# A change to a kernel

A Trainium2 kernel in raw Bass. Each change is traced through the code before it is run; then its result is given, and at the end why.

## The inputs

From the reference program:

~~~python
kernel_name = 'mk_gnn_preln_d4_gnn_r32_cd4fd2'
~~~

The reference program's inputs, by name, type and shape:

~~~text
x: float32 [3125, 64]
src: int32 [53125]
dst: int32 [53125]
edge_attr_64: float32 [53125, 64]
edge_weight: float32 [53125]
L1_gnn_W: float32 [64, 64]
L1_gnn_b: float32 [64]
L2_gnn_W_self: float32 [64, 64]
L2_gnn_W_neigh: float32 [64, 64]
L3_gnn_msg_W1: float32 [192, 128]
L3_gnn_msg_b1: float32 [128]
L3_gnn_msg_W2: float32 [128, 64]
L3_gnn_msg_b2: float32 [64]
L3_gnn_node_W1: float32 [128, 128]
L3_gnn_node_b1: float32 [128]
L3_gnn_node_W2: float32 [128, 64]
L3_gnn_node_b2: float32 [64]
L3_gnn_ln_scale: float32 [64]
L3_gnn_ln_offset: float32 [64]
~~~

## The kernel

This version passes the check below. Parts that the changes do not touch are left out, as marked.

~~~python
from contextlib import ExitStack
import concourse.bass as bass
from concourse import mybir
F32 = mybir.dt.float32
F16 = mybir.dt.float16
BF16 = mybir.dt.bfloat16
I32 = mybir.dt.int32
ALU = mybir.AluOpType
ACT = mybir.ActivationFunctionType
AX = mybir.AxisListType
N = 3125
E = 53125
D = 64
HID = 128
P = 128
NC = -(-N // P)
NPAD = NC * P
LASTN = N - (NC - 1) * P
T = -(-E // P)
FULL = E // P
TAIL = E - FULL * P
G = 4
Q = 4
IT = T // (G * Q)
ROUNDS = -(-NC // 4)
LAST_GROUP = T // G - 1
LAST_EDGES = E - LAST_GROUP * G * P
EPS = 1e-5
W = 128
assert T == G * Q * IT
B = 16
NB = -(-N // B)
WIDE = NB * B
KB = 4
BC = P // B
LASTB = NB - (NC - 1) * BC
KC, KG = 20, 5
THR = 208
def build(nc, x, src, dst, edge_attr, edge_weight, w1, b1, w2s, w2n, mw1, mb1, mw2, mb2,
          nw1, nb1, nw2, nb2, ln_scale, ln_offset, out):
    with ExitStack() as ctx:
        def sb(name, shape, dt=F32):
            return ctx.enter_context(nc.sbuf_tensor(name, shape, dt))
        def sem(name):
            return ctx.enter_context(nc.semaphore(name))
        table = nc.dram_tensor("table", [NPAD, D], F32, kind="Internal").ap()
        pr_table = nc.dram_tensor("pr_table", [NPAD + W, HID], F32, kind="Internal").ap()
        drel_flat = nc.dram_tensor("drel_flat", [T * P], F32, kind="Internal").ap()
        A = sb("A", [P, NC, WIDE], BF16)
        a_words = A[:, :, :].rearrange("p s d -> p (s d)").bitcast(F32)
        carved = {"prep": 0, "l3": 0}
        def carve(phase, n):
            at = carved[phase]
            carved[phase] = at + n
            assert at + n <= NC * WIDE // 2
            return a_words[:, at:at + n]
# ... lines 57 to 68 left out
        first_row = sb("first_row", [1, THR], I32)
        ident = sb("ident", [P, P])
        iota_row = sb("iota_row", [P, P])
        iota_p = sb("iota_p", [P, 1])
        iota_l = sb("iota_l", [P, P], F16)
        iota_r = sb("iota_r", [P, NC * B], F16)
        block_key = sb("block_key", [P, NC * BC])
        chunk_start = sb("chunk_start", [P, NC])
        ones = sb("ones", [P, 1])
        ones_row = sb("ones_row", [1, P])
        neg_half = sb("neg_half", [P, NC])
        w1_sb = sb("w1_sb", [D, D])
        w2_cat = sb("w2_cat", [D, 2 * D])
        w2_t = sb("w2_t", [2 * D, D])
        mw1_r = sb("mw1_r", [D, HID])
        b1_bc = sb("b1_bc", [P, D])
        xs = sb("xs", [P, NC, D])
        cur = sb("cur", [P, NC, D])
        pair = sb("pair", [P, NC * 2 * D])
        acc_mem = sb("acc_mem", [P, NPAD + W])
# ... lines 89 to 92 left out
        dinv0 = sb("dinv0", [P, NC])
        dinv0sq = sb("dinv0sq", [P, NC])
        dinv1 = sb("dinv1", [P, NC])
        rdeg = sb("rdeg", [P, NC])
        idx = sb("idx", [P, Q, G], I32)
        key_r, key_l, dst_c = (pair[:, k * 4 * P:(k + 1) * 4 * P] for k in range(3))
        total = pair[:, NC * D:2 * NC * D].rearrange("p (c d) -> p c d", d=D)
        hop = pair[:, 0:NC * D].rearrange("p (c d) -> p c d", d=D)
        rows1 = pair[:, 0:Q * G * D].rearrange("p (q j d) -> p q j d", q=Q, j=G)
        onehot1 = pair[:, Q * G * D:Q * G * (D + W)].rearrange("p (q j w) -> p q j w", q=Q, j=G)
        turn1 = pair[0:D, Q * G * (D + W):Q * G * (D + W) + P]
        h_nb = pair[:, :].rearrange("p (c d) -> p c d", d=2 * D)
        hs = h_nb[:, :, 0:D]
        nb = h_nb[:, :, D:2 * D]
        acc_h = acc_mem[:, :].bitcast(BF16)
        hot_r = acc_h[:, 0:2 * KB * NC * B].rearrange("p (b k v) -> p b k v", b=2, k=KB)
        hot_l = acc_h[:, 2 * KB * NC * B:2 * KB * (NC * B + P)].rearrange("p (b k v) -> p b k v", b=2, k=KB)
        w_parts = acc_h[:, 2 * KB * (NC * B + P):2 * KB * (NC * B + P) + 4 * P * 4].rearrange("p (t v) -> p t v", v=4)
        x_parts = acc_h[:, 0:NC * 3 * D].rearrange("p (s k d) -> p s k d", k=3, d=D)
        ln_tmp = acc_mem[:, 0:NC * D].rearrange("p (c d) -> p c d", d=D)
        acc_t = acc_mem[0:D, :]
        cur_h = cur[:, :, :].rearrange("p c d -> p (c d)").bitcast(BF16)
        hot_d = cur_h[:, 0:KG * 4 * P].rearrange("p (g k v) -> p g k v", g=KG, k=4)
        chunk_dst = cur[:, :, :].rearrange("p c d -> p (c d)")[:, KG * 2 * P:KG * 2 * P + KC]
        X = carve("l3", Q * G * 2 * D).rearrange("p (q j d) -> p q j d", q=Q, j=G)
        onehot3 = carve("l3", Q * G * W).rearrange("p (q j w) -> p q j w", q=Q, j=G)
        onehot_t = carve("l3", Q * G * P).rearrange("p (q e) -> p q e", q=Q)
        drel_bc = carve("l3", Q * G * P).rearrange("p (q e) -> p q e", q=Q)
        prw = carve("l3", Q * G * HID).rearrange("p (q j h) -> p q j h", q=Q, j=G)
        x_t = carve("l3", 2 * G * P).rearrange("p (r e) -> p r e", r=2)
# ... lines 123 to 140 left out
        big = ctx.enter_context(nc.psum_tensor("big", [P, 4, 512], F32))
        seg = ctx.enter_context(nc.psum_tensor("seg", [P, 4, 512], F32))
        big_nodes = big[:, :, :].rearrange("p a b -> p (a b)")[:, 0:NC * D].rearrange("p (c d) -> p c d", d=D)
# ... lines 144 to 147 left out
        drel_stored = sem("drel_stored")
        hots_ready = [sem(f"hots_ready{b}") for b in range(2)]
        block_built = [sem(f"block_built{b}") for b in range(2)]
        block_kept = [sem(f"block_kept{b}") for b in range(2)]
        hot_d_ready = [sem(f"hot_d_ready{g}") for g in range(KG)]
        hot_d_used = [sem(f"hot_d_used{g}") for g in range(KG)]
        chunk_dst_step = sem("chunk_dst_step")
        hop_done = [sem(f"hop_done{b}") for b in range(2)]
        hop_kept = [sem(f"hop_kept{b}") for b in range(2)]
        gathered = [sem(f"gathered{q}") for q in range(Q)]
        idx_ready = [sem(f"idx_ready{q}") for q in range(Q)]
        onehot_ready = [sem(f"onehot_ready{q}") for q in range(Q)]
        seg_done = [sem(f"seg_done{q}") for q in range(Q)]
        edges_loaded = [sem(f"edges_loaded{q}") for q in range(Q)]
        drel_loaded = [sem(f"drel_loaded{q}") for q in range(Q)]
# ... lines 163 to 171 left out
        dve_chain = sem("dve_chain")
        pool_chain = sem("pool_chain")
        table_ready, table_stored = sem("table_ready"), sem("table_stored")
        rstd_in, rstd_out = sem("rstd_in"), sem("rstd_out")
        waits_carried = sem("waits_carried")
        tail_loaded = sem("tail_loaded")
        events = {}
        def ev(name):
            if name not in events:
                events[name] = sem(name)
            return events[name]
        def load_nodes(eng, row, at, n, top):
            _, v = nc.values_load_multi_w_load_instructions(
                row[0:1, bass.ds(at, n)], engines=[eng.engine], min_val=0, max_val=top,
                skip_runtime_bounds_check_because="node or tile numbers, bounded where they were made")
            return v
        block = ctx.enter_context(nc.Block())
        @block.sync
        def _(sp):
# ... lines 191 to 198 left out
            sp.dma_start(base_row[:, 0:FULL], dst[0:FULL * P].rearrange("(a t e) -> a t e", a=1, e=P)[:, :, 0],
                         allow_slow_non_contiguous=True).then_inc(ld_base, 16)
            sp.dma_start(base_row[:, FULL:T], dst[FULL * P:FULL * P + 1].rearrange("(a t) -> a t", a=1)).then_inc(ld_base, 16)
            for a, b in ((w1_sb[:, :], w1), (w2_cat[:, 0:D], w2s), (w2_cat[:, D:2 * D], w2n),
# ... lines 203 to 208 left out
            sp.wait_ge(fills, 9)
            sp.dma_start(pr_table[NPAD:NPAD + W, :], ident[:, :]).then_inc(ev("pr_stored"), 16)
            sp.wait_ge(table_ready, 1)
            sp.dma_start(table.rearrange("(c p) d -> p c d", p=P), cur[:, :, :]).then_inc(table_stored, 16)
            sp.wait_ge(ev("adjacency_over"), 1)
            for a, b in ((mw1_se[0:D, :], mw1[0:D, :]), (mw1_se[D:2 * D, :], mw1[2 * D:3 * D, :]),
# ... lines 215 to 255 left out
        def _(pool):
            pool.memset(raw_dst[:, 3 * P:4 * P], 1000000).then_inc(pads, 1)
            pool.memset(raw_src[:, 3 * P:4 * P], 0).then_inc(pads, 1)
            pool.memset(raw_w[:, 3 * P:4 * P], 0.0).then_inc(pads, 1)
            pool.memset(xs[:, NC - 1, :], 0.0).then_inc(pads, 1)
            pool.memset(ident[:, :], 0.0).then_inc(pool_chain, 1)
            pool.wait_ge(pool_chain, 1)
            pool.affine_select(out=ident[:, :], in_=ident[:, :], compare_op=ALU.not_equal, fill=1.0,
                               base=0, pattern=[[-1, P]], channel_multiplier=1).then_inc(fills, 1)
            for tile, pattern, per_partition in (
                    (iota_row[:, :], [[1, P]], 0), (iota_p[:, :], [[1, 1]], 1), (iota_l[:, :], [[1, P]], 0),
                    (iota_r[:, :], [[1, NC * B]], 0), (block_key[:, :], [[P, NC * BC]], 0), (chunk_start[:, :], [[P, NC]], 0),
                    (starts, [[B, THR]], 0)):
                pool.iota(tile, pattern, base=0, channel_multiplier=per_partition,
                          allow_small_or_imprecise_dtypes=True).then_inc(fills, 1)
            pool.memset(ones[:, :], 1.0)
            pool.memset(neg_half[:, :], -0.5)
            pool.memset(ones_row[:, :], 1.0).then_inc(fills, 1)
            def powers(k):
                pool.wait_ge(rstd_in, k)
                pool.tensor_tensor(st_b[:, :], st_a[:, :], neg_half[:, :], ALU.pow).then_inc(rstd_out, 1)
            def gathers(g, rows):
                pool.wait_ge(table_stored, 16 * (g + 1))
                with pool.Fori(0, IT) as it:
                    for q in range(Q):
                        pool.wait_ge(idx_ready[q], g * IT + it + 1)
                        pool.wait_ge(seg_done[q], 1 + g * IT + it)
                        pool.sem_inc(waits_carried, 1)
                        for j in range(G):
                            pool.indirect_dma_start(
                                out=rows[:, q, j, 0:D], out_offset=None, in_=table,
                                in_offset=bass.IndirectOffsetOnAxis(ap=idx[:, q, j:j + 1], axis=0)).then_inc(gathered[q], 16)
            pool.wait_ge(fills, 9)
            powers(1)
            pool.wait_ge(ev("keys_ready"), 1)
            pool.wait_ge(ev("ranges_ready"), 1)
            def degree_hots(c):
                first = load_nodes(pool, first_row, c * BC, 1, T)[0]
                for g in range(KG):
                    pool.wait_ge(hot_d_used[g], 1 + c)
                pool.tensor_tensor(chunk_dst, dst_c[:, bass.ds(first, KC)], chunk_start[:, bass.ds(c, 1)].broadcast_to([P, KC]),
                                   ALU.subtract).then_inc(chunk_dst_step, 1)
                pool.wait_ge(chunk_dst_step, 1 + c)
                pool.sem_inc(waits_carried, 1)
                for g in range(KG):
                    for k in range(4):
                        op = pool.tensor_scalar(hot_d[:, g, k, :], iota_row[:, :], chunk_dst[:, 4 * g + k:4 * g + k + 1], None, ALU.is_equal)
                    op.then_inc(hot_d_ready[g], 1)
            with pool.Fori(0, NC) as c:
                degree_hots(c)
            powers(2)
            powers(3)
            powers(4)
            gathers(0, rows1)
            powers(5)
            powers(6)
            gathers(1, X)
            powers(7)
        def copy_idx(act, g, it, q):
            act.wait_ge(seg_done[q], 1 + g * IT + it)
            nc.scalar.copy(idx[:, q, :], src_i[:, bass.ds(it * (Q * G) + q * G, G)]).then_inc(idx_ready[q], 1)
        @block.scalar
        def _(act):
            for free in x_t_ready + hid_ready + msg_ready + block_kept:
                act.sem_inc(free, 1)
            act.wait_ge(ev("keys_ready"), 1)
            act.wait_ge(ev("ranges_ready"), 1)
            act.wait_ge(drel_stored, 32)
            def keep_blocks(c, blocks):
                for j in range(blocks):
                    b = j % 2
                    act.wait_ge(block_built[b], c * (BC // 2) + j // 2 + 2)
                    nc.scalar.copy(A[:, :, bass.ds(c * P + j * B, B)],
                                   big[:, b, 0:NC * B].rearrange("p (s d) -> p s d", d=B)).then_inc(block_kept[b], 1)
            with act.Fori(0, NC - 1) as c:
                keep_blocks(c, BC)
            keep_blocks(NC - 1, LASTB)
            for c in range(NC):
                act.wait_ge(ev("turn1_ps"), c + 1)
                nc.scalar.copy(turn1, seg[0:D, 0, 0:P]).then_inc(ev("turn1_ready"), 1)
            with act.Fori(0, IT) as it:
                for q in range(Q):
                    copy_idx(act, 0, it, q)
            for k in range(ROUNDS):
                n = min(4, NC - 4 * k) * P
                act.wait_ge(ev("turn2_ps"), k + 1)
                if k >= 2:
                    act.wait_ge(ev("turn2_used"), k - 1)
                nc.scalar.copy(turn2_ring[:, k % 2, 0:n], seg[:, k % 2, 0:n]).then_inc(ev("turn2_ready"), 1)
            for k in range(ROUNDS):
                n = min(4, NC - 4 * k) * P
                act.wait_ge(ev("h_ps"), k + 1)
                nc.scalar.copy(h_t[:, 4 * k * P:4 * k * P + n], seg[0:D, k % 4, 0:n]).then_inc(ev("h_t"), 1)
            for k in range(ROUNDS):
                chunks = min(4, NC - 4 * k)
                act.wait_ge(ev("pr_ps"), k + 1)
                nc.scalar.copy(pr_sb[:, 4 * k:4 * k + chunks, :],
                               big[:, k % 4, 0:chunks * HID].rearrange("p (c h) -> p c h", h=HID)).then_inc(ev("pr_copied"), 1)
            act.wait_ge(ev("pr_copied"), ROUNDS)
            act.sem_inc(ev("pr_ready"), 1)
            act.wait_ge(ld_l3, 15 * 16)
            with act.Fori(0, IT) as it:
                for q in range(Q):
                    copy_idx(act, 1, it, q)
                for s in range(Q + 2):
                    if s < Q:
                        r, k = s % 2, it * 2 + s // 2
                        act.wait_ge(transposed[r], k + 1)
                        act.wait_ge(hid_done[r], 1 + k)
                        nc.scalar.copy(x_t[:, r, :], big[:, r, :]).then_inc(x_t_ready[r], 1)
                    if 1 <= s <= Q:
                        r, k = (s - 1) % 2, it * 2 + (s - 1) // 2
                        act.wait_ge(hid_done[r], k + 2)
                        act.wait_ge(msg_done[r], 1 + k)
                        nc.scalar.activation(hid_t[:, r, :], big[:, 2 + r, :], ACT.Relu, bias=mb1_sb).then_inc(hid_ready[r], 1)
                    if s >= 2:
                        q = s - 2
# ... lines 373 to 387 left out
        def _(pe):
# ... lines 389 to 402 left out
            pe.wait_ge(ld_w, 16 * 5)
            nc.tensor.transpose(banks[7][:, 0:D], w2_cat[:, :], ident[0:D, 0:D]).then_inc(ev("w2_ps"), 1)
            pe.wait_ge(ev("keys_ready"), 1)
            pe.wait_ge(ev("ranges_ready"), 1)
            def blocks_and_degrees(c, blocks):
                first = load_nodes(pe, first_row, c * BC, 1, T)[0]
                degree_groups = 0
                for j in range(blocks):
                    b = j % 2
                    use = c * (BC // 2) + j // 2
                    pe.wait_ge(hots_ready[b], use + 1)
                    pe.wait_ge(block_kept[b], use + 1)
                    for k in range(KB):
                        op = nc.tensor.matmul(big[:, b, 0:NC * B], hot_l[:, b, k, :], hot_r[:, b, k, :], start=(k == 0), stop=(k == KB - 1))
                    op.then_inc(block_built[b], 1)
                    while degree_groups < (j + 1) * KG // blocks:
                        g = degree_groups
                        pe.wait_ge(hot_d_ready[g], c + 1)
                        for k in range(4):
                            t = 4 * g + k
                            op = nc.tensor.matmul(seg[:, 0, bass.ds(c * 4, 4)], hot_d[:, g, k, :], w_parts[:, bass.ds(first + t, 1), :],
                                                  start=(t == 0), stop=(t == KC - 1))
                        op.then_inc(hot_d_used[g], 1)
                        degree_groups += 1
            with pe.Fori(0, NC - 1) as c:
                blocks_and_degrees(c, BC)
            blocks_and_degrees(NC - 1, LASTB)
            for b in range(2):
                pe.wait_ge(block_kept[b], 1 + NB // 2)
            pe.sem_inc(ev("degrees_ps"), 1)
            def dense_sums(n):
                pe.wait_ge(ev("parts_ready"), n + 1)
                def chunk(c, b, use, wide=P):
                    pe.wait_ge(hop_kept[b], use)
                    for s in range(NC):
                        at = c * P
                        op = nc.tensor.matmul(seg[0:wide, 2 + b, 0:3 * D], A[:, s, bass.ds(at, wide)], x_parts[:, s, :, :],
                                              start=(s == 0), stop=(s == NC - 1))
                    op.then_inc(hop_done[b], 1)
                with pe.Fori(0, NC // 2) as i:
                    for b in range(2):
                        chunk(2 * i + b, b, 1 + n * (NC // 2 + 1 - b) + i)
                chunk(NC - 1, 0, 1 + n * (NC // 2 + 1) + NC // 2, wide=LASTB * B)
            for n in range(3):
                dense_sums(n)
            pe.wait_ge(ev("conv1_in"), 1)
            for c in range(NC):
                nc.tensor.transpose(seg[0:D, 0, 0:P], cur[:, c, :], ident[:, :]).then_inc(ev("turn1_ps"), 1)
                pe.wait_ge(ev("turn1_ready"), c + 1)
                nc.tensor.matmul(big_nodes[:, c, :], turn1, w1_sb[:, :], start=(c % 8 == 0), stop=True,
                                 skip_group_check=True).then_inc(ev("turn1_used"), 1)
                pe.wait_ge(ev("turn1_used"), c + 1)
            with pe.Fori(0, IT) as it:
# ... lines 456 to 544 left out
            for k in range(ROUNDS + 1):
                if k < ROUNDS:
# ... lines 547 to 550 left out
                    nc.tensor.matmul(seg[:, k % 4, 0:n], nw1_h, h_t[:, cols], start=True, stop=False)
                    nc.tensor.matmul(seg[:, k % 4, 0:n], nw1_a, acc_t[:, cols], start=False, stop=True).then_inc(ev("y1_ps"), 1)
                if k >= 1:
                    pe.wait_ge(ev("y1_ready"), k)
                    for c in range(4 * k - 4, min(4 * k, NC)):
                        op = nc.tensor.matmul(big_nodes[:, c, :], y1_t[:, (k - 1) % 2, (c % 4) * P:(c % 4 + 1) * P], nw2_sb,
                                              start=True, stop=True)
                    op.then_inc(ev("y1_used"), 1)
        @block.vector
        def _(dve):
            dve.sem_inc(acc_step, Q * G)
            for free in hop_kept:
                dve.sem_inc(free, 1)
            links = [0]
            pows = [0]
            def link(op):
                links[0] += 1
                op.then_inc(dve_chain, 1)
                dve.wait_ge(dve_chain, links[0])
            def per_node(v):
                return v[:, :].rearrange("p (c a) -> p c a", a=1).broadcast_to([P, NC, D])
            def per_feature(v):
                return v.rearrange("p (a d) -> p a d", a=1).broadcast_to([P, NC, D])
            def invsqrt():
                pows[0] += 1
                dve.wait_ge(rstd_out, pows[0])
            def normalize(dst_, src_, tmp=ln_tmp):
                link(dve.tensor_reduce(st_a[:, :], src_, AX.X, ALU.add))
                link(dve.tensor_scalar(st_c[:, :], st_a[:, :], 1.0 / D, None, ALU.mult))
                link(dve.tensor_tensor(dst_, src_, per_node(st_c), ALU.subtract))
                link(dve.tensor_tensor(tmp, dst_, dst_, ALU.mult))
                link(dve.tensor_reduce(st_c[:, :], tmp, AX.X, ALU.add))
                dve.tensor_scalar(st_a[:, :], st_c[:, :], 1.0 / D, EPS, ALU.mult, ALU.add).then_inc(rstd_in, 1)
                invsqrt()
                link(dve.tensor_tensor(dst_, dst_, per_node(st_b), ALU.mult))
            def pre_ln(h):
                normalize(h, xs[:, :, :])
                link(dve.tensor_scalar(h, h, 0.0, None, ALU.max))
            def split(value, parts, rest):
                link(dve.tensor_copy(parts(0), value))
                link(dve.tensor_tensor(rest, value, parts(0), ALU.subtract))
                link(dve.tensor_copy(parts(1), rest))
                link(dve.tensor_tensor(rest, rest, parts(1), ALU.subtract))
                link(dve.tensor_copy(parts(2), rest))
            def edge_pass(n, onehot, weighted=False, l3=False):
                with dve.Fori(0, IT) as it:
                    for q in range(Q):
# ... lines 598 to 607 left out
                        if l3:
                            dve.wait_ge(drel_loaded[q], (it + 1) * 16)
                            dve.tensor_scalar(onehot_t[:, q, :], drel_bc[:, q, :], iota_p[:, 0:1], None, ALU.is_equal).then_inc(onehot_t_ready[q], 1)
                    for q in range(Q):
                        base = it * (Q * G) + q * G
                        bank = q % 2 if l3 else q
                        nodes = load_nodes(dve, base_row, base, G, N - 1)
                        dve.wait_ge(seg_done[q], 2 + n * IT + it)
                        for j in range(G):
                            dve.wait_ge(acc_step, Q * G + n * T + base + j)
                            window = acc_t[:, bass.ds(nodes[j], W)]
                            dve.tensor_tensor(window, window, seg[0:D, bank, j * W:(j + 1) * W], ALU.add).then_inc(acc_step, 1)
            def dense_sums(n, out_):
                def chunk(c, b, use, wide=P):
                    dve.wait_ge(hop_done[b], use)
                    dve.tensor_reduce(out_[0:wide, bass.ds(c, 1), :], seg[0:wide, 2 + b, 0:3 * D].rearrange("p (a k d) -> p a d k", a=1, k=3),
                                      AX.X, ALU.add).then_inc(hop_kept[b], 1)
                with dve.Fori(0, NC // 2) as i:
                    for b in range(2):
                        chunk(2 * i + b, b, 1 + n * (NC // 2 + 1 - b) + i)
                chunk(NC - 1, 0, 1 + n * (NC // 2 + 1) + NC // 2, wide=LASTB * B)
                dve.wait_ge(hop_kept[0], 1 + (n + 1) * (NC // 2 + 1))
                dve.wait_ge(hop_kept[1], 1 + (n + 1) * (NC // 2))
            dve.wait_ge(ld_edges, 9 * 16)
            dve.wait_ge(fills, 9)
            dve.tensor_scalar(dst_hi, raw_dst, 4, 7, ALU.logical_shift_right, ALU.logical_shift_left)
            dve.tensor_scalar(dst_lo, raw_dst, B - 1, None, ALU.bitwise_and)
            dve.tensor_scalar(src_hi, raw_src, 7, 4, ALU.logical_shift_right, ALU.logical_shift_left)
            link(dve.tensor_scalar(src_lo, raw_src, P - 1, None, ALU.bitwise_and))
            link(dve.tensor_copy(dst_t, raw_dst))
            dve.sem_inc(ev("dst_t_ready"), 1)
            dve.tensor_tensor(key_r_t, src_hi, dst_lo, ALU.add).then_inc(ev("key_r_t_ready"), 1)
            dve.tensor_tensor(key_l_t, src_lo, dst_hi, ALU.add).then_inc(ev("key_l_t_ready"), 1)
            dve.tensor_tensor(drel_t.rearrange("p (c e) -> p c e", e=P), raw_dst.rearrange("p (c e) -> p c e", e=P),
                              raw_dst.rearrange("p (c e) -> p c e", e=P)[:, :, 0:1].broadcast_to([P, 4, P]), ALU.subtract).then_inc(ev("drel_t_ready"), 1)
            dve.tensor_copy(src_t, raw_src).then_inc(ev("src_t_ready"), 1)
            for c in range(4):
# ... lines 645 to 647 left out
            for b, t in enumerate((dst_c, key_r, key_l, drel[:, :], src_i[:, :], wcol[:, :])):
                link(dve.tensor_copy(t, banks[b]))
            link(dve.memset(w_parts, 1.0))
            split(wcol[:, :], lambda k: w_parts[:, :, 1 + k], w_res)
            dve.wait_ge(ev("w2_ps"), 1)
            link(dve.tensor_copy(w2_t[:, :], banks[7][:, 0:D]))
            dve.sem_inc(ev("keys_ready"), 3)
            dve.wait_ge(ev("counts_ps"), 1)
            link(dve.tensor_scalar(first_row[:, :], banks[6][0:1, 0:THR], 1.0, 0.0, ALU.subtract, ALU.max))
            dve.sem_inc(ev("ranges_ready"), 3)
            dve.wait_ge(ld_x, 32)
            dve.wait_ge(ld_base, 32)
            normalize(total, xs[:, :, :], tmp=scratch)
            link(dve.tensor_scalar(total, total, 0.0, None, ALU.max))
            def block_hots(c, blocks):
                firsts = load_nodes(dve, first_row, c * BC, blocks, T)
                for j in range(blocks):
                    b = j % 2
                    dve.wait_ge(block_built[b], c * (BC // 2) + j // 2 + 1)
                    for k in range(KB):
                        t = firsts[j] + k
                        dve.tensor_scalar(hot_r[:, b, k, :], iota_r[:, :], key_r[:, bass.ds(t, 1)], None, ALU.is_equal)
                        op = dve.tensor_scalar(hot_l[:, b, k, :], iota_l[:, :], block_key[:, bass.ds(c * BC + j, 1)],
                                               key_l[:, bass.ds(t, 1)], ALU.add, ALU.is_equal)
                    op.then_inc(hots_ready[b], 1)
            with dve.Fori(0, NC - 1) as c:
                block_hots(c, BC)
            block_hots(NC - 1, LASTB)
            dve.wait_ge(ev("degrees_ps"), 1)
            for g in range(KG):
                dve.wait_ge(hot_d_used[g], 1 + NC)
            link(dve.tensor_copy(deg[:, :, :], seg[:, 0, 0:4 * NC].rearrange("p (c a) -> p c a", a=4)))
            link(dve.tensor_scalar(rdeg[:, :], deg[:, :, 0], 1.0, None, ALU.max))
            dve.tensor_copy(st_a[:, :], rdeg[:, :]).then_inc(rstd_in, 1)
            link(dve.tensor_scalar(st_c[:, :], deg[:, :, 0], 0.0, None, ALU.is_gt))
            invsqrt()
# ... lines 684 to 688 left out
            link(dve.tensor_scalar(dinv1[:, :], deg[:, :, 1], 0.0, None, ALU.is_gt))
            link(dve.tensor_tensor(st_c[:, :], deg[:, :, 1], dinv1[:, :], ALU.mult))
            link(dve.tensor_tensor(st_c[:, :], st_c[:, :], dinv1[:, :], ALU.subtract))
            dve.tensor_scalar(st_a[:, :], st_c[:, :], 1.0, None, ALU.add).then_inc(rstd_in, 1)
            invsqrt()
            link(dve.tensor_tensor(dinv1[:, :], dinv1[:, :], st_b[:, :], ALU.mult))
            def split_features(value, rest):
                split(value, lambda k: x_parts[:, :, k, :], rest)
                dve.sem_inc(ev("parts_ready"), 1)
            link(dve.memset(hop[:, NC - 1, :], 0.0))
            link(dve.tensor_tensor(cur[:, :, :], total, per_node(dinv0), ALU.mult))
            for n in range(3):
                split_features(cur[:, :, :], hop)
                dense_sums(n, hop)
                link(dve.tensor_tensor(cur[:, :, :], hop, per_node(dinv0), ALU.mult))
                link(dve.tensor_tensor(total, total, cur[:, :, :], ALU.add))
                if n < 2:
                    link(dve.tensor_tensor(cur[:, :, :], hop, per_node(dinv0sq), ALU.mult))
            link(dve.tensor_scalar(total, total, 0.25, None, ALU.mult))
            link(dve.tensor_tensor(xs[:, :, :], xs[:, :, :], total, ALU.add))
            pre_ln(cur[:, :, :])
            link(dve.tensor_tensor(cur[:, :, :], cur[:, :, :], per_node(dinv1), ALU.mult))
            link(dve.memset(acc_t, 0.0))
            dve.sem_inc(table_ready, 1)
            dve.sem_inc(ev("conv1_in"), 1)
            edge_pass(0, onehot1, weighted=True)
            dve.wait_ge(ev("conv1_out"), 1)
            link(dve.tensor_tensor(hop, big_nodes, per_node(dinv1), ALU.mult))
            link(dve.tensor_tensor(hop, hop, per_feature(b1_bc[:, :]), ALU.add))
            link(dve.scalar_tensor_tensor(xs[:, :, :], hop, 0.0, xs[:, :, :], ALU.max, ALU.add))
            pre_ln(hs)
            dve.wait_ge(table_stored, 16)
            split_features(hs, cur[:, :, :])
            link(dve.memset(cur[:, NC - 1, :], 0.0))
            dense_sums(3, cur)
            link(dve.tensor_tensor(nb, cur[:, :, :], per_node(rdeg), ALU.mult))
            dve.sem_inc(ev("nb_ready"), 1)
            dve.wait_ge(ev("turn2_used"), ROUNDS)
            link(dve.tensor_tensor(xs[:, :, :], xs[:, :, :], big_nodes, ALU.add))
            dve.sem_inc(ev("adjacency_over"), 1)
            pre_ln(hs)
            link(dve.memset(acc_t, 0.0))
# ... lines 731 to 733 left out
            edge_pass(1, onehot3, l3=True)
            dve.wait_ge(ev("y1_used"), ROUNDS)
            dve.wait_ge(ld_l3, 15 * 16)
            link(dve.tensor_tensor(nb, big_nodes, per_feature(nb2_bc), ALU.add))
# ... lines 738 to 740 left out
            link(dve.tensor_tensor(hs, hs, cur[:, :, :], ALU.add))
            dve.tensor_tensor(xs[:, :, :], xs[:, :, :], hs, ALU.add).then_inc(ev("out_ready"), 1)
_INS = ['x', 'src', 'dst', 'edge_attr_64', 'edge_weight', 'L1_gnn_W', 'L1_gnn_b', 'L2_gnn_W_self', 'L2_gnn_W_neigh',
        'L3_gnn_msg_W1', 'L3_gnn_msg_b1', 'L3_gnn_msg_W2', 'L3_gnn_msg_b2', 'L3_gnn_node_W1', 'L3_gnn_node_b1',
        'L3_gnn_node_W2', 'L3_gnn_node_b2', 'L3_gnn_ln_scale', 'L3_gnn_ln_offset']
_OUTS = [((N, D), 'float32')]
def kernel(**inputs):
# ... lines 748 to 753 left out
    for name in _INS:
        a = _np.ascontiguousarray(inputs[name])
        arrays[f"in_{name}_dram"] = a
        args.append(nc.dram_tensor(f"in_{name}_dram", a.shape, _mybir.dt.from_np(a.dtype), kind="ExternalInput").ap())
    for i, (shape, dtype) in enumerate(_OUTS):
        dt = _mybir.dt.from_np(_np.dtype(dtype))
        args.append(nc.dram_tensor(f"out_{i}_dram", shape, dt, kind="ExternalOutput").ap())
# ... lines 761 to 765 left out
~~~

## The check

Each version is built for the chip and then run in the instruction-level simulator with its race detector on. The run must end, and the outputs must be finite and agree with the reference within bounds. A version can fail by a data race, a semaphore race, a deadlock, NaN or inf, wrong values, a read of memory that it has not written, or a refusal by the build. The simulator fills memory that was never written with NaN and refuses most reads of bytes that still belong to an earlier tile.

## Change 1, to the kernel above

~~~diff
--- before.py
+++ after.py
@@ -35,6 +35,7 @@
 BC = P // B
 LASTB = NB - (NC - 1) * BC
 KC, KG = 20, 5
+LOW = 2048.0
 THR = 208
 def build(nc, x, src, dst, edge_attr, edge_weight, w1, b1, w2s, w2n, mw1, mb1, mw2, mb2,
           nw1, nb1, nw2, nb2, ln_scale, ln_offset, out):
@@ -46,7 +47,7 @@
         table = nc.dram_tensor("table", [NPAD, D], F32, kind="Internal").ap()
         pr_table = nc.dram_tensor("pr_table", [NPAD + W, HID], F32, kind="Internal").ap()
         drel_flat = nc.dram_tensor("drel_flat", [T * P], F32, kind="Internal").ap()
-        A = sb("A", [P, NC, WIDE], BF16)
+        A = sb("A", [P, NC, WIDE], F16)
         a_words = A[:, :, :].rearrange("p s d -> p (s d)").bitcast(F32)
         carved = {"prep": 0, "l3": 0}
         def carve(phase, n):
@@ -77,6 +78,7 @@
         ones = sb("ones", [P, 1])
         ones_row = sb("ones_row", [1, P])
         neg_half = sb("neg_half", [P, NC])
+        join = sb("join", [P, D])
         w1_sb = sb("w1_sb", [D, D])
         w2_cat = sb("w2_cat", [D, 2 * D])
         w2_t = sb("w2_t", [2 * D, D])
@@ -104,16 +106,17 @@
         h_nb = pair[:, :].rearrange("p (c d) -> p c d", d=2 * D)
         hs = h_nb[:, :, 0:D]
         nb = h_nb[:, :, D:2 * D]
-        acc_h = acc_mem[:, :].bitcast(BF16)
+        acc_h = acc_mem[:, :].bitcast(F16)
         hot_r = acc_h[:, 0:2 * KB * NC * B].rearrange("p (b k v) -> p b k v", b=2, k=KB)
         hot_l = acc_h[:, 2 * KB * NC * B:2 * KB * (NC * B + P)].rearrange("p (b k v) -> p b k v", b=2, k=KB)
-        w_parts = acc_h[:, 2 * KB * (NC * B + P):2 * KB * (NC * B + P) + 4 * P * 4].rearrange("p (t v) -> p t v", v=4)
-        x_parts = acc_h[:, 0:NC * 3 * D].rearrange("p (s k d) -> p s k d", k=3, d=D)
+        w_parts = acc_mem[:, :].bitcast(BF16)[:, 2 * KB * (NC * B + P):2 * KB * (NC * B + P) + 4 * P * 4].rearrange("p (t v) -> p t v", v=4)
+        half = NC * 2 * D
+        x_parts = [m.bitcast(F16)[:, 0:half].rearrange("p (s k d) -> p s k d", k=2, d=D)
+                   for m in (acc_mem[:, 0:half // 2], pair[:, 0:half // 2])]
+        sums_t = acc_mem[:, half // 2:half // 2 + 2 * 4 * P].rearrange("p (r e) -> p r e", r=2)
         ln_tmp = acc_mem[:, 0:NC * D].rearrange("p (c d) -> p c d", d=D)
         acc_t = acc_mem[0:D, :]
-        cur_h = cur[:, :, :].rearrange("p c d -> p (c d)").bitcast(BF16)
-        hot_d = cur_h[:, 0:KG * 4 * P].rearrange("p (g k v) -> p g k v", g=KG, k=4)
-        chunk_dst = cur[:, :, :].rearrange("p c d -> p (c d)")[:, KG * 2 * P:KG * 2 * P + KC]
+        hot_d = cur[:, :, :].rearrange("p c d -> p (c d)").bitcast(F16)[:, 0:KG * 4 * P].rearrange("p (g k v) -> p g k v", g=KG, k=4)
         X = carve("l3", Q * G * 2 * D).rearrange("p (q j d) -> p q j d", q=Q, j=G)
         onehot3 = carve("l3", Q * G * W).rearrange("p (q j w) -> p q j w", q=Q, j=G)
         onehot_t = carve("l3", Q * G * P).rearrange("p (q e) -> p q e", q=Q)
@@ -151,9 +154,6 @@
         block_kept = [sem(f"block_kept{b}") for b in range(2)]
         hot_d_ready = [sem(f"hot_d_ready{g}") for g in range(KG)]
         hot_d_used = [sem(f"hot_d_used{g}") for g in range(KG)]
-        chunk_dst_step = sem("chunk_dst_step")
-        hop_done = [sem(f"hop_done{b}") for b in range(2)]
-        hop_kept = [sem(f"hop_kept{b}") for b in range(2)]
         gathered = [sem(f"gathered{q}") for q in range(Q)]
         idx_ready = [sem(f"idx_ready{q}") for q in range(Q)]
         onehot_ready = [sem(f"onehot_ready{q}") for q in range(Q)]
@@ -287,22 +287,6 @@
                                 in_offset=bass.IndirectOffsetOnAxis(ap=idx[:, q, j:j + 1], axis=0)).then_inc(gathered[q], 16)
             pool.wait_ge(fills, 9)
             powers(1)
-            pool.wait_ge(ev("keys_ready"), 1)
-            pool.wait_ge(ev("ranges_ready"), 1)
-            def degree_hots(c):
-                first = load_nodes(pool, first_row, c * BC, 1, T)[0]
-                for g in range(KG):
-                    pool.wait_ge(hot_d_used[g], 1 + c)
-                pool.tensor_tensor(chunk_dst, dst_c[:, bass.ds(first, KC)], chunk_start[:, bass.ds(c, 1)].broadcast_to([P, KC]),
-                                   ALU.subtract).then_inc(chunk_dst_step, 1)
-                pool.wait_ge(chunk_dst_step, 1 + c)
-                pool.sem_inc(waits_carried, 1)
-                for g in range(KG):
-                    for k in range(4):
-                        op = pool.tensor_scalar(hot_d[:, g, k, :], iota_row[:, :], chunk_dst[:, 4 * g + k:4 * g + k + 1], None, ALU.is_equal)
-                    op.then_inc(hot_d_ready[g], 1)
-            with pool.Fori(0, NC) as c:
-                degree_hots(c)
             powers(2)
             powers(3)
             powers(4)
@@ -330,12 +314,22 @@
             with act.Fori(0, NC - 1) as c:
                 keep_blocks(c, BC)
             keep_blocks(NC - 1, LASTB)
+            def copy_sums(n):
+                for k in range(ROUNDS):
+                    cols = min(4 * P, WIDE - 4 * k * P)
+                    act.wait_ge(ev("sums_ps"), n * ROUNDS + k + 1)
+                    if n * ROUNDS + k >= 2:
+                        act.wait_ge(ev("sums_nodes"), n * ROUNDS + k - 1)
+                    nc.scalar.copy(sums_t[:, k % 2, 0:cols], seg[:, 2 + k % 2, 0:cols]).then_inc(ev("sums_t"), 1)
+            for n in range(3):
+                copy_sums(n)
             for c in range(NC):
                 act.wait_ge(ev("turn1_ps"), c + 1)
                 nc.scalar.copy(turn1, seg[0:D, 0, 0:P]).then_inc(ev("turn1_ready"), 1)
             with act.Fori(0, IT) as it:
                 for q in range(Q):
                     copy_idx(act, 0, it, q)
+            copy_sums(3)
             for k in range(ROUNDS):
                 n = min(4, NC - 4 * k) * P
                 act.wait_ge(ev("turn2_ps"), k + 1)
@@ -431,18 +425,26 @@
                 pe.wait_ge(block_kept[b], 1 + NB // 2)
             pe.sem_inc(ev("degrees_ps"), 1)
             def dense_sums(n):
-                pe.wait_ge(ev("parts_ready"), n + 1)
-                def chunk(c, b, use, wide=P):
-                    pe.wait_ge(hop_kept[b], use)
+                parts = x_parts[n % 2 if n < 3 else 0]
+                pe.wait_ge(ev("parts_ready"), [1, 1 + ROUNDS, 1 + 2 * ROUNDS, 2 + 2 * ROUNDS][n])
+                def turn_round(k):
+                    pe.wait_ge(ev("sums_t"), n * ROUNDS + k + 1)
+                    for c in range(4 * k, min(4 * k + 4, NC)):
+                        wide = min(P, WIDE - c * P)
+                        op = nc.tensor.matmul(big_nodes[0:wide, c, :], sums_t[:, k % 2, (c % 4) * P:(c % 4) * P + wide], join[:, :],
+                                              start=True, stop=True)
+                    op.then_inc(ev("sums_nodes"), 1)
+                for k in range(ROUNDS):
+                    cols = min(4 * P, WIDE - 4 * k * P)
+                    if n * ROUNDS + k >= 2:
+                        pe.wait_ge(ev("sums_t"), n * ROUNDS + k - 1)
                     for s in range(NC):
-                        at = c * P
-                        op = nc.tensor.matmul(seg[0:wide, 2 + b, 0:3 * D], A[:, s, bass.ds(at, wide)], x_parts[:, s, :, :],
+                        op = nc.tensor.matmul(seg[:, 2 + k % 2, 0:cols], parts[:, s, :, :], A[:, s, 4 * k * P:4 * k * P + cols],
                                               start=(s == 0), stop=(s == NC - 1))
-                    op.then_inc(hop_done[b], 1)
-                with pe.Fori(0, NC // 2) as i:
-                    for b in range(2):
-                        chunk(2 * i + b, b, 1 + n * (NC // 2 + 1 - b) + i)
-                chunk(NC - 1, 0, 1 + n * (NC // 2 + 1) + NC // 2, wide=LASTB * B)
+                    op.then_inc(ev("sums_ps"), 1)
+                    if k:
+                        turn_round(k - 1)
+                turn_round(ROUNDS - 1)
             for n in range(3):
                 dense_sums(n)
             pe.wait_ge(ev("conv1_in"), 1)
@@ -559,8 +561,6 @@
         @block.vector
         def _(dve):
             dve.sem_inc(acc_step, Q * G)
-            for free in hop_kept:
-                dve.sem_inc(free, 1)
             links = [0]
             pows = [0]
             def link(op):
@@ -617,19 +617,10 @@
                             dve.wait_ge(acc_step, Q * G + n * T + base + j)
                             window = acc_t[:, bass.ds(nodes[j], W)]
                             dve.tensor_tensor(window, window, seg[0:D, bank, j * W:(j + 1) * W], ALU.add).then_inc(acc_step, 1)
-            def dense_sums(n, out_):
-                def chunk(c, b, use, wide=P):
-                    dve.wait_ge(hop_done[b], use)
-                    dve.tensor_reduce(out_[0:wide, bass.ds(c, 1), :], seg[0:wide, 2 + b, 0:3 * D].rearrange("p (a k d) -> p a d k", a=1, k=3),
-                                      AX.X, ALU.add).then_inc(hop_kept[b], 1)
-                with dve.Fori(0, NC // 2) as i:
-                    for b in range(2):
-                        chunk(2 * i + b, b, 1 + n * (NC // 2 + 1 - b) + i)
-                chunk(NC - 1, 0, 1 + n * (NC // 2 + 1) + NC // 2, wide=LASTB * B)
-                dve.wait_ge(hop_kept[0], 1 + (n + 1) * (NC // 2 + 1))
-                dve.wait_ge(hop_kept[1], 1 + (n + 1) * (NC // 2))
             dve.wait_ge(ld_edges, 9 * 16)
             dve.wait_ge(fills, 9)
+            link(dve.tensor_copy(join[0:D, :], ident[0:D, 0:D]))
+            link(dve.tensor_scalar(join[D:2 * D, :], ident[D:2 * D, D:2 * D], 1.0 / LOW, None, ALU.mult))
             dve.tensor_scalar(dst_hi, raw_dst, 4, 7, ALU.logical_shift_right, ALU.logical_shift_left)
             dve.tensor_scalar(dst_lo, raw_dst, B - 1, None, ALU.bitwise_and)
             dve.tensor_scalar(src_hi, raw_src, 7, 4, ALU.logical_shift_right, ALU.logical_shift_left)
@@ -651,16 +642,17 @@
             split(wcol[:, :], lambda k: w_parts[:, :, 1 + k], w_res)
             dve.wait_ge(ev("w2_ps"), 1)
             link(dve.tensor_copy(w2_t[:, :], banks[7][:, 0:D]))
-            dve.sem_inc(ev("keys_ready"), 3)
+            dve.sem_inc(ev("keys_ready"), 1)
             dve.wait_ge(ev("counts_ps"), 1)
             link(dve.tensor_scalar(first_row[:, :], banks[6][0:1, 0:THR], 1.0, 0.0, ALU.subtract, ALU.max))
-            dve.sem_inc(ev("ranges_ready"), 3)
+            dve.sem_inc(ev("ranges_ready"), 1)
             dve.wait_ge(ld_x, 32)
             dve.wait_ge(ld_base, 32)
             normalize(total, xs[:, :, :], tmp=scratch)
             link(dve.tensor_scalar(total, total, 0.0, None, ALU.max))
             def block_hots(c, blocks):
                 firsts = load_nodes(dve, first_row, c * BC, blocks, T)
+                groups = 0
                 for j in range(blocks):
                     b = j % 2
                     dve.wait_ge(block_built[b], c * (BC // 2) + j // 2 + 1)
@@ -670,6 +662,14 @@
                         op = dve.tensor_scalar(hot_l[:, b, k, :], iota_l[:, :], block_key[:, bass.ds(c * BC + j, 1)],
                                                key_l[:, bass.ds(t, 1)], ALU.add, ALU.is_equal)
                     op.then_inc(hots_ready[b], 1)
+                    while groups < (j + 1) * KG // blocks:
+                        dve.wait_ge(hot_d_used[groups], 1 + c)
+                        for k in range(4):
+                            t = firsts[0] + 4 * groups + k
+                            op = dve.tensor_scalar(hot_d[:, groups, k, :], iota_l[:, :], chunk_start[:, bass.ds(c, 1)],
+                                                   dst_c[:, bass.ds(t, 1)], ALU.add, ALU.is_equal)
+                        op.then_inc(hot_d_ready[groups], 1)
+                        groups += 1
             with dve.Fori(0, NC - 1) as c:
                 block_hots(c, BC)
             block_hots(NC - 1, LASTB)
@@ -692,18 +692,30 @@
             dve.tensor_scalar(st_a[:, :], st_c[:, :], 1.0, None, ALU.add).then_inc(rstd_in, 1)
             invsqrt()
             link(dve.tensor_tensor(dinv1[:, :], dinv1[:, :], st_b[:, :], ALU.mult))
-            def split_features(value, rest):
-                split(value, lambda k: x_parts[:, :, k, :], rest)
-                dve.sem_inc(ev("parts_ready"), 1)
-            link(dve.memset(hop[:, NC - 1, :], 0.0))
+            def split_features(buf, value, rest, cols=slice(0, NC)):
+                parts = x_parts[buf]
+                link(dve.tensor_copy(parts[:, cols, 0, :], value))
+                link(dve.tensor_tensor(rest, value, parts[:, cols, 0, :], ALU.subtract))
+                link(dve.tensor_scalar(parts[:, cols, 1, :], rest, LOW, None, ALU.mult))
             link(dve.tensor_tensor(cur[:, :, :], total, per_node(dinv0), ALU.mult))
+            split_features(0, cur[:, :, :], hop)
+            dve.sem_inc(ev("parts_ready"), 1)
             for n in range(3):
-                split_features(cur[:, :, :], hop)
-                dense_sums(n, hop)
-                link(dve.tensor_tensor(cur[:, :, :], hop, per_node(dinv0), ALU.mult))
-                link(dve.tensor_tensor(total, total, cur[:, :, :], ALU.add))
-                if n < 2:
-                    link(dve.tensor_tensor(cur[:, :, :], hop, per_node(dinv0sq), ALU.mult))
+                for k in range(ROUNDS):
+                    cols = slice(4 * k, min(4 * k + 4, NC))
+                    rows = slice(0, LASTB * B if k == ROUNDS - 1 else P)
+                    wide = cols.stop - cols.start
+                    sums = big_nodes[rows, cols, :]
+                    dve.wait_ge(ev("sums_nodes"), n * ROUNDS + k + 1)
+                    link(dve.tensor_tensor(cur[rows, cols, :], sums, per_node(dinv0)[rows, cols, :], ALU.mult))
+                    link(dve.tensor_tensor(total[rows, cols, :], total[rows, cols, :], cur[rows, cols, :], ALU.add))
+                    if n < 2:
+                        parts = x_parts[(n + 1) % 2]
+                        link(dve.tensor_tensor(cur[rows, cols, :], sums, per_node(dinv0sq)[rows, cols, :], ALU.mult))
+                        link(dve.tensor_copy(parts[rows, cols, 0, :], cur[rows, cols, :]))
+                        link(dve.tensor_tensor(cur[rows, cols, :], cur[rows, cols, :], parts[rows, cols, 0, :], ALU.subtract))
+                        link(dve.tensor_scalar(parts[rows, cols, 1, :], cur[rows, cols, :], LOW, None, ALU.mult))
+                        dve.sem_inc(ev("parts_ready"), 1)
             link(dve.tensor_scalar(total, total, 0.25, None, ALU.mult))
             link(dve.tensor_tensor(xs[:, :, :], xs[:, :, :], total, ALU.add))
             pre_ln(cur[:, :, :])
@@ -718,10 +730,14 @@
             link(dve.scalar_tensor_tensor(xs[:, :, :], hop, 0.0, xs[:, :, :], ALU.max, ALU.add))
             pre_ln(hs)
             dve.wait_ge(table_stored, 16)
-            split_features(hs, cur[:, :, :])
-            link(dve.memset(cur[:, NC - 1, :], 0.0))
-            dense_sums(3, cur)
-            link(dve.tensor_tensor(nb, cur[:, :, :], per_node(rdeg), ALU.mult))
+            split_features(0, hs, cur[:, :, :])
+            dve.sem_inc(ev("parts_ready"), 1)
+            link(dve.memset(nb[:, NC - 1, :], 0.0))
+            for k in range(ROUNDS):
+                cols = slice(4 * k, min(4 * k + 4, NC))
+                rows = slice(0, LASTB * B if k == ROUNDS - 1 else P)
+                dve.wait_ge(ev("sums_nodes"), 3 * ROUNDS + k + 1)
+                link(dve.tensor_tensor(nb[rows, cols, :], big_nodes[rows, cols, :], per_node(rdeg)[rows, cols, :], ALU.mult))
             dve.sem_inc(ev("nb_ready"), 1)
             dve.wait_ge(ev("turn2_used"), ROUNDS)
             link(dve.tensor_tensor(xs[:, :, :], xs[:, :, :], big_nodes, ALU.add))
~~~

### Trace

1. The hunks in order.
- `LOW = 2048.0`; `A` and `acc_h` become F16; new SBUF tile `join` [128, 64].
- `w_parts` stays BF16; `x_parts` becomes two F16 views (in `acc_mem`, in `pair`); new `sums_t`; `hot_d` becomes F16; `chunk_dst` goes.
- Semaphores `chunk_dst_step`, `hop_done`, `hop_kept` go.
- Pool loses `degree_hots` and its waits.
- ACT gains `copy_sums` (`seg` banks 2, 3 to `sums_t`; `sums_ps`, `sums_nodes`, `sums_t`).
- PE `dense_sums` is rewritten, with `turn_round` into `big_nodes`.
- DVE loses `dense_sums`, fills `join`, increments `keys_ready` and `ranges_ready` by 1, builds `hot_d`, and reads `big_nodes` round by round.

2. Numbers. NC = 25, NPAD = 3200, T = 416, ROUNDS = 7, NB = 196, WIDE = 3136, LASTB = 4, half = 3200. `x_parts[0]` is words 0..1599 of `acc_mem`, `sums_t` words 1600..2623, within 3328. `x_parts[1]` is words 0..1599 of `pair`, the same bytes as `hop`; `total` is words 1600..3199, disjoint. Growth is 256 bytes for `join`.

3. Are the dtypes of the degree matmul legal? It reads `hot_d[:, g, k, :]`, now F16, against `w_parts`, still BF16; before, both were BF16. The Trainium skill does not say whether two different 16-bit types may meet in one matmul. A refusal by the build is possible, and this stays open. The other matmuls are matched: `hot_l`, `hot_r` F16; `parts`, `A` F16; `sums_t`, `join` F32.

4. `keys_ready` and `ranges_ready` at 1. ACT and PE run `wait_ge(ev("keys_ready"), 1)`; one increment of 1 meets both. The printed code shows no wait for 3. The initial increments of `hot_d_used` and `block_built` are in lines left out.

5. `hot_d` on DVE. `dve.wait_ge(hot_d_used[groups], 1 + c)` precedes the writes. With 8 blocks, `(j + 1) * KG // blocks` gives 0, 1, 1, 2, 3, 3, 4, 5, the same schedule as PE. PE at block j waits `hots_ready`, then `hot_d_ready[g] >= c + 1`; DVE emits them in that order, its `hot_d` writes need only uses from chunk c − 1, and its `block_built` waits need PE only through block j − 2. No cycle forms. The index `firsts[0] + 19` can reach 435, inside the 512 columns of `dst_c`. The compare `iota_l + chunk_start == dst_c` runs in fp32 and is exact.

6. `join` is written after `fills >= 9` through `link`, long before `parts_ready`. Rows 64..127 scale the low part by 1/2048, which undoes `LOW`. The order is closed by the first `parts_ready` wait.

7. Counts. `parts_ready`: 1, plus 7 for n = 0, plus 7 for n = 1, plus 1 for layer 2, gives 1, 8, 15, 16, matching `[1, 1 + ROUNDS, 1 + 2 * ROUNDS, 2 + 2 * ROUNDS]`. `sums_ps`, `sums_t`, `sums_nodes` each rise 7 per n. At the boundary n = 1, k = 0, the `seg` bank is 2, last used at n = 0, k = 6; PE waits only `sums_t >= 6` there, but `turn_round(6)` of n = 0 already waited `sums_t >= 7`. ACT's write of slot 0 follows `sums_ps >= 8`, which comes after `parts_ready >= 8` and hence `sums_nodes >= 7`. Both are ordered.

8. PSUM banks of `big_nodes`. Chunk c occupies words 64c..64c+63, so a bank holds 8 chunks: rounds 0 and 1 share bank 0, rounds 2 and 3 bank 1, rounds 4 and 5 bank 2. DVE reads chunks 0..3 after `sums_nodes >= 1`. PE's `turn_round(1)` writes chunks 4..7 after `sums_t >= 2` only; it never waits for DVE. Does that overlap? Nothing orders it. The Trainium skill, "PSUM — Partial Sum Buffer", states that two engines on one bank and quadrant collide even at disjoint columns. Timing: `turn_round(1)` is issued behind the 25 matmuls of round 2, each 512 wide, about 5 µs or more, while DVE's two PSUM reads are its first and third linked operations of the round. The overlap is unordered in n = 0 but may not occur in time. This is a possible bank conflict.

9. Who writes `x_parts[1]` before PE reads it at n = 1? PE reads `parts[:, s, :, :]` for every s in 0..24 on all 128 partitions. During n = 0 DVE writes `parts[rows, cols, ...]`, and for k = 6 `rows = slice(0, 64)`, `cols = slice(24, 25)`. So chunk 24, partitions 64..127, words 1536..1599 of `pair`, get no split values. The `memset(hop[:, NC - 1, :], 0.0)` is removed in this change.

10. What do those bytes hold? `split_features(0, cur[:, :, :], hop)` writes `rest = hop` on all partitions, so they are written: the fp32 residual `cur − fp16(cur)` for nodes 3136..3199. These are padding nodes. `xs[:, NC - 1, :]` was set to 0, and its normalisation gives 0 · (1e-5)^−0.5 = 0, so `total` is 0 there. `cur = total * dinv0`, and `dinv0` comes from `rdeg`, bounded below by 1, and the `is_gt` mask; its last lines are left out. With `dinv0` finite the residual is 0, and the F16 reading is 0. The suspicion of NaN closes on that write.

11. `x_parts[0]` at n = 2: chunk 24, partitions 64..127 keep the zeros of the first split. `hot_r` and `hot_l` were overwritten by that full split, after `degrees_ps`. At n = 3, `split_features(0, hs, cur)` writes all partitions again. `sums_t` overlaps `hot_l` and `w_parts` (words 2112..3135); ACT writes it only after `sums_ps`, which follows `parts_ready`, which follows the `hot_d_used >= 1 + NC` waits. Ordered.

12. Later neighbours. `pre_ln(cur)` writes `ln_tmp` over `x_parts[0]` after `sums_nodes >= 21`, when PE's reads are complete; matmuls finish in order. `memset(acc_t)` likewise follows the last read of `sums_t`. `total` and `nb` keep zeros in the padding rows, `nb` by the new memset. At n = 3 PE's writes of `big_nodes` follow `parts_ready >= 16`, after DVE's conv1 reads. The turn2 matmuls are left out.

13. Precision. Counts in `A` are small integers; two fp16 parts carry about 22 bits; residual times 2048 stays in range. No value fault appears.

14. Weighing. The values, counts and first writes hold. Two faults remain: the F16 against BF16 matmul, met first but resting on a rule the Trainium skill does not say, and the unordered sharing of a `big` bank between `turn_round(1)` and DVE's read of chunks 0..3, which the printed lines show with no closing wait, repeated in rounds 2/3 and 4/5 of every n. The forecast is a data race by PSUM bank conflict, with a pass possible if the accesses never coincide.

Verdict before the run: it fails with a data race (chance of passing: 36 in 100).

### Result

The version failed with a data race.

~~~text
PsumBankConflict: PSUM bank conflict (core 0): PE WRITE(big) and the earlier DVE READ(big) both use PSUM bank 0, partitions 0-31, and nothing orders them: the earlier instruction is DVE instruction #2126 and engine PE is only synchronized with DVE instructions through #2123.
Prior Instruction I-4187 : DVE TensorTensor wait:S[dve_chain]>=43 out=[dt.float32@cur_set:[[1600, 128], [1, 256]]] in=[dt.float32@big_set:[[2048, 128], [1, 256]], dt.float32@dinv0sq_set:[[25, 128], [1, 4], [0, 64]]] op=AluOpType.mult  update:S[dve_chain]++1
Current Instruction I-1730 :  PE Matmult wait:S[sums_t]>=2 out=[dt.float32@big_set+256:[[2048, 128], [1, 64]]] in=[dt.float32@join_set:[[64, 128], [1, 64]], dt.float32@acc_mem_set+2112:[[3328, 128], [1, 128]]] start_tensor_calc=True stop_tensor_calc=True tile_size=(128, 128) tile_position=(0, 0) 
~~~

## Trying a fix

Step 8 found it. PE's write is `turn_round(1)` of n = 0 (`sums_t` >= 2, word 256 of `big`); the DVE read is round 0's `dinv0sq` product over words 0 to 255. Both use bank 0. Reads must follow both writes of a bank, in both loops.

~~~diff
--- before.py
+++ after.py
@@ -707,5 +707,5 @@
                     wide = cols.stop - cols.start
                     sums = big_nodes[rows, cols, :]
-                    dve.wait_ge(ev("sums_nodes"), n * ROUNDS + k + 1)
+                    dve.wait_ge(ev("sums_nodes"), n * ROUNDS + min(k | 1, ROUNDS - 1) + 1)
                     link(dve.tensor_tensor(cur[rows, cols, :], sums, per_node(dinv0)[rows, cols, :], ALU.mult))
                     link(dve.tensor_tensor(total[rows, cols, :], total[rows, cols, :], cur[rows, cols, :], ALU.add))
@@ -737,5 +737,5 @@
                 cols = slice(4 * k, min(4 * k + 4, NC))
                 rows = slice(0, LASTB * B if k == ROUNDS - 1 else P)
-                dve.wait_ge(ev("sums_nodes"), 3 * ROUNDS + k + 1)
+                dve.wait_ge(ev("sums_nodes"), 3 * ROUNDS + min(k | 1, ROUNDS - 1) + 1)
                 link(dve.tensor_tensor(nb[rows, cols, :], big_nodes[rows, cols, :], per_node(rdeg)[rows, cols, :], ALU.mult))
             dve.sem_inc(ev("nb_ready"), 1)
~~~

Within each n the waits become 2, 2, 4, 4, 6, 6, 7, so both rounds of a bank are written before DVE reads it. The next n starts behind `parts_ready`. No deadlock arises, because PE and ACT need nothing from DVE inside one n. No count or space changes. What remains is a hidden fault in later, partly left-out phases or a value error, neither of which the printed lines suggest. Chance of passing: 86 in 100.

The patched version passed the check.

The run confirms that the patched version passes, though it was not run on a chip. The patch cures the fault by ordering DVE's reads of a bank after both rounds' writes. It gives up the overlap of the reads of rounds 0, 2 and 4 with the next round's `turn_round`. The try's "Reads must follow both writes of a bank" names one of two orders: a wait in PE for DVE's last read of the bank, before the odd round's writes, would order the same pair. The n = 3 hunk was not tested alone, though its loop shares banks in the same way.

## Why change 1 failed

The rule that decides the case is in the Trainium skill, "PSUM — Partial Sum Buffer": two engines on one bank and quadrant collide even at disjoint columns, so order is owed per bank and quadrant and not per byte.

Before the change, PE alternated `seg` banks 2 and 3 and waited for `hop_kept[b]` before it wrote a bank again. The change has ACT empty those banks and makes DVE read `big_nodes` instead, where rounds 0 and 1, 2 and 3, and 4 and 5 share a bank. Inside one n, PE has no wait for DVE's reads there: `turn_round(1)` waits only for `sums_t`.

A chip would be harmed whenever the two accesses overlap in time, with a collision error and wrong data read (not run).

The trace in hindsight. Step 8 decided it. Step 11 is false in one detail, which did not affect the verdict: the full split into `x_parts[0]` covers words 0..1599 of `acc_mem`, which is `hot_r` alone, while `hot_l` lies at words 1600..2111 and is overwritten by `sums_t`. Step 14's hope of a pass "if the accesses never coincide" does not survive the message: the DVE read had come earlier, and the report rests on missing order, not on overlap in time. The runs settle step 3's doubt: the build accepted F16 `hot_d` against BF16 `w_parts`, and the patched version passed with that pairing unchanged, so step 14 was wrong to count that matmul among its two faults; on a chip the pairing is not run. Steps 4, 10 and 12 rested partly on left-out lines, and step 8's timing was an estimate.

To carry over. When a change pipelines TensorE writes and VectorE reads through slices of one PSUM tensor, map each round to its 2 KiB bank and its quadrants of 32 partitions. Check that every write is ordered against every read of the same bank and quadrant, even where the columns are disjoint: either the write waits for the last read, or the read waits for all the writes that share its bank and quadrant.
